# Audio transformer layer: patch embedding, sixteen-head attention, quantised feed-forward

A Trainium2 kernel in raw Bass, and a series of changes to it. Each change is traced through the code, then its result is given.

The kernel handles 448 rows as four tiles of 112 rows: it normalises and embeds the patches, runs sixteen attention heads, then normalises, quantises and applies a feed-forward product. The sync engine issues the loads and stores, the tensor engine accumulates each tile's stream in `acc[t]`, one PSUM bank per tile, and uses four more banks as scratch. The scalar and vector engines evacuate those banks and split fp32 operands into high and low parts, while a `Fori` loop with two buffer slots walks the heads. All ordering between engines is written by hand with semaphores; a load adds 16 on landing and a compute instruction adds 1. At the end each result piece is copied from `acc[t]` to `h_sb` and stored after its copy is signalled.

## The inputs

The reference program's inputs, by name, type and shape:

~~~text
x: float32 [64, 125, 64]
L0_tok_W: float32 [1024, 512]
L0_tok_b: float32 [512]
L0_tok_g1: float32 [1024]
L0_tok_b1: float32 [1024]
L0_tok_g2: float32 [512]
L0_tok_b2: float32 [512]
L0_attn_W_Q: float32 [16, 128, 512]
L0_attn_W_K: float32 [16, 128, 512]
L0_attn_W_V: float32 [16, 128, 512]
L0_attn_W_O: float32 [16, 512, 128]
L0_ffn_weight: float32 [512, 512]
L0_ffn_weight_scale: float32 []
L0_ffn_bias: float32 [512]
~~~

## The kernel

This version passes the check below. Parts that the changes do not touch are left out, as marked.

~~~python
import math
from contextlib import ExitStack
import concourse.bass as bass
from concourse import mybir
ALU = mybir.AluOpType
ACT = mybir.ActivationFunctionType
AX = mybir.AxisListType
F32 = mybir.dt.float32
F32R = mybir.dt.float32r
BF16 = mybir.dt.bfloat16
I32 = mybir.dt.int32
BATCH, PATCHES = 64, 7
ROWS = BATCH * PATCHES
IN_DIM = 1024
D = 512
WARM_START, WARM_NORM, WARM_SCALE = 14, 6, 8
HEADS, E = 16, 128
TILES = 4
TR = ROWS // TILES
KIN = IN_DIM // 128
PIECES = ((0, slice(0, D // 2)), (0, slice(D // 2, D))) + tuple((t, slice(0, D)) for t in range(1, TILES))
RESULTS = tuple((t, slice(0, D)) for t in range(TILES - 1)) + ((TILES - 1, slice(0, D // 2)),
                                                               (TILES - 1, slice(D // 2, D)))
B_LO = 32
TOKW_PIECES = ((0, 2), (2, 4), (4, 6), (6, 8))
KD = D // 128
QKV = 3 * KD * E
WCOLS = QKV + D
SCALE = 1.0 / math.sqrt(E)
LN_EPS, NORM_EPS = 1e-6, 1e-5
ROOTS = {0: LN_EPS, 2 * TILES + 1: NORM_EPS, TILES + 2: LN_EPS, 2 * TILES + 2: NORM_EPS,
# ... lines 32 to 34 left out
QUANTUM_MIN = 1.5 * 2.0 ** (20 - 6)
NEWTON_SCALE = 2.0 ** 26
NEWTON_STEPS = (3.0, 12.0, 768.0)
RSQRT_SEED = float(0x5F3759DF - 2 ** 31)
def audio_tower(nc, patches, tok_w, heads_w, ffn_w, tok_g1, tok_b1, tok_b, tok_g2, tok_b2,
                ffn_scale, ffn_bias, mask, ident, out):
    with ExitStack() as ctx:
        def sb(name, shape, dt=F32):
            return ctx.enter_context(nc.sbuf_tensor(name, shape, dt))
        def sem(name):
            return ctx.enter_context(nc.semaphore(name))
# ... lines 46 to 48 left out
        b1_col = sb("b1_col", [128, KIN])
        tok_b_raw = sb("tok_b_raw", [B_LO + 1, D])
        tok_b_split = sb("tok_b_split", [B_LO + 1, D], F32R)
        ffn_b_raw = sb("ffn_b_raw", [B_LO + 1, D])
        ffn_b_split = sb("ffn_b_split", [B_LO + 1, D], F32R)
        g2_row = sb("g2_row", [TR, D])
        b2_row = sb("b2_row", [TR, D])
# ... lines 56 to 58 left out
        xt = sb("xt", [128, 2, KIN * TR])
        h_sb = sb("h_sb", [TR, TILES, D])
        hn_sb = sb("hn_sb", [TR, TILES, D])
        ht_hi = sb("ht_hi", [128, KD, ROWS], F32R)
# ... lines 63 to 88 left out
        NCOL = 4 * TILES
        LAST = 3 * TILES
# ... lines 91 to 95 left out
        nmr = sb("nmr", [TR, NCOL])
        eps_4 = sb("eps_4", [TR, len(ROOTS)])
        root = sb("root", [TR, len(ROOTS)])
        last_root = sb("last_root", [TR, TILES])
        ones_sb = sb("ones_sb", [TR, TR])
        ones_r = sb("ones_r", [B_LO + 1, TR], F32R)
        tile_max = sb("tile_max", [TR, TILES])
        row_max = sb("row_max", [TR, 1])
# ... lines 104 to 106 left out
        bank = [ctx.enter_context(nc.psum_tensor(f"bank{i}", [128, 512], F32)) for i in range(4)]
        acc = [ctx.enter_context(nc.psum_tensor(f"acc{t}", [128, D], F32)) for t in range(TILES)]
# ... lines 109 to 113 left out
        rows_landed = sem("rows_landed")
        late_landed = sem("late_landed")
        x_landed = [sem(f"x_landed{t}") for t in range(TILES)]
        x0_rest_landed = sem("x0_rest_landed")
        tokw_landed = [sem(f"tokw_landed{i}") for i in range(len(TOKW_PIECES))]
        raw_landed = [sem(f"raw_landed{s}") for s in range(2)]
        ffnw_landed = sem("ffnw_landed")
# ... lines 121 to 143 left out
        s_ps = sem("s_ps")
        s_read = sem("s_read")
        shifted = sem("shifted")
        exp_ok = sem("exp_ok")
        prob_ok = sem("prob_ok")
        pt_ps, pt_ok = sem("pt_ps"), sem("pt_ok")
        vn_ps, vn_ok = sem("vn_ps"), sem("vn_ok")
        z_ps, z_hi_ok, z_lo_ok = sem("z_ps"), sem("z_hi_ok"), sem("z_lo_ok")
        o_ps = sem("o_ps")
        softmax_step = sem("softmax_step")
        ffnw_scaled = sem("ffnw_scaled")
        ffnw_hi_ok = sem("ffnw_hi_ok")
        ffnw_lo_ok = sem("ffnw_lo_ok")
        ones_ok = sem("ones_ok")
        mean_ok = sem("mean_ok")
        magnitude_ok = sem("magnitude_ok")
        centred = sem("centred")
        last_root_ok = sem("last_root_ok")
        row_max_ok = sem("row_max_ok")
        max_ps = sem("max_ps")
        factor_ok = sem("factor_ok")
        quantum_ok = sem("quantum_ok")
        scaled_ok = sem("scaled_ok")
        ffn_b_cleared = sem("ffn_b_cleared")
        ffn_b_hi_ok = sem("ffn_b_hi_ok")
        ffn_b_lo_ok = sem("ffn_b_lo_ok")
        xq_ok = sem("xq_ok")
        xqt_ps = sem("xqt_ps")
        xqt_ok = sem("xqt_ok")
        y_ps = sem("y_ps")
        y_ok = sem("y_ok")
        ht_bank = (bank[0], bank[1], bank[3], bank[3])
        block = ctx.enter_context(nc.Block())
        def flat_ffnw(w):
            return w[:].rearrange("p k n -> p (k n)")
        def loop_heads(eng, step):
            with eng.Fori(0, (HEADS - 2) // 2) as i:
                step(i * 2 + 1, i, 1)
                step(i * 2 + 2, i + 1, 0)
        @block.sync
        def _(sp):
            def load(dst, src, landed):
                sp.dma_start(dst, src).then_inc(landed, 16)
            def load_tokw(i):
                a, b = TOKW_PIECES[i]
                load(tokw_raw[:, a:b, :], tok_w[:, a:b, :], tokw_landed[i])
            for c, landed in ((slice(0, 512), x_landed[0]), (slice(512, IN_DIM), x0_rest_landed)):
                load(x_in[:, 0, c], patches[0][:, c], landed)
            load(ident_sb[:], ident, ident_landed)
            load(g1_col[:], tok_g1, cols_landed)
            load(b1_col[:], tok_b1, cols_landed)
            load(x_in[:, 1, :], patches[1], x_landed[1])
            load_tokw(0)
            load_tokw(1)
            load_tokw(2)
            load(x_in[:, 2, :], patches[2], x_landed[2])
            load_tokw(3)
            load(tok_b_raw[:], tok_b, tok_b_landed)
            load(x_in[:, 3, :], patches[3], x_landed[3])
            load(g2_row[:], tok_g2.to_broadcast([TR, D]), rows_landed)
            load(b2_row[:], tok_b2.to_broadcast([TR, D]), rows_landed)
            load(mask_sb[:], mask, late_landed)
            load(ffn_scale_col[:], ffn_scale.to_broadcast([128, 1]), late_landed)
            sp.wait_ge(ffn_b_cleared, 1)
            for row in (0, B_LO):
                load(ffn_b_raw[row:row + 1, :], ffn_bias, late_landed)
            for s in range(2):
                sp.dma_start(raw[:, s, :], heads_w[s]).then_inc(raw_landed[s], 16)
            sp.dma_start(ffnw_raw[:], ffn_w).then_inc(ffnw_landed, 16)
            def load_head(h, _, s):
                sp.wait_ge(outw_hi_ok, h)
                sp.wait_ge(outw_lo_ok, h)
                sp.dma_start(raw[:, 1 - s, :], heads_w[h + 1]).then_inc(raw_landed[1 - s], 16)
            loop_heads(sp, load_head)
            for i, (t, c) in enumerate(RESULTS):
                sp.wait_ge(y_ok, i + 1)
                sp.dma_start(out[t][:, c], h_sb[:, t, c]).then_inc(out_stored, 16)
            sp.wait_ge(out_stored, 16 * len(RESULTS))
        @block.tensor
        def _(pe):
            def split_product(ps, hi, lo, whi, wlo, first, last):
                nc.tensor.matmul(ps, hi, whi, start=first, stop=False, skip_group_check=True)
                nc.tensor.matmul(ps, hi, wlo, start=False, stop=False, skip_group_check=True)
                return nc.tensor.matmul(ps, lo, whi, start=False, stop=last, skip_group_check=True)
            def keep_warm(n, ps):
                for _ in range(n):
                    nc.tensor.matmul(ps[0:TR, 0:TR], ones_sb[:], ones_sb[:], start=True, stop=True,
                                     skip_group_check=True)
            def keep_warm_wide(n):
                for _ in range(n):
                    nc.tensor.matmul(bank[0][:, 0:ROWS], ones_wide[:, 0:128], ones_wide[:, 0:ROWS], start=True,
                                     stop=True, skip_group_check=True)
            def patch_transposes(t):
                if t == 0:
                    pe.wait_ge(ident_landed, 16)
                    pe.wait_ge(x0_half_normed, 1)
                else:
                    pe.wait_ge(x_normed, t + 1)
                if t >= 2:
# ... lines 243 to 251 left out
            def embed(t, half):
                for k in range(half * KIN // 2, (half + 1) * KIN // 2):
# ... lines 254 to 256 left out
                    pe.wait_ge(xt_ok, KIN * t + k + 1)
                    nc.tensor.matmul(acc[t][0:TR, :], xt[:, t % 2, k * TR:(k + 1) * TR], tokw_raw[:, k, :],
                                     start=(k == 0), stop=False, skip_group_check=True)
                if half == 1:
                    if t == 0:
                        pe.wait_ge(tok_b_lo_ok, 1)
                    nc.tensor.matmul(acc[t][0:TR, :], ones_r[:], tok_b_split[:], start=False, stop=True,
                                     skip_group_check=True).then_inc(tok_ps, 1)
            def stream_transposes(t):
                pe.wait_ge(hn_ok, t + 1)
                if t <= 1:
                    pe.wait_ge(xt_ok, KIN * (TILES - 1))
                if t == 2:
                    pe.wait_ge(xt_ok, KIN * TILES)
                for k in range(KD):
                    last = nc.tensor.transpose(ht_bank[t][:, k * TR:(k + 1) * TR],
                                               hn_sb[:, t, k * 128:(k + 1) * 128], ident_sb[0:TR, 0:TR])
                last.then_inc(ht_ps, 1)
            pe.wait_ge(ones_ok, 3)
            keep_warm(WARM_START, acc[TILES - 1])
            patch_transposes(0)
            for t in range(TILES):
                embed(t, 0)
                if t + 1 < TILES:
                    patch_transposes(t + 1)
                else:
                    stream_transposes(1)
                embed(t, 1)
# ... lines 285 to 288 left out
            def project(which, ps, s, done=None, rows=slice(0, ROWS), chunks=range(KD)):
                for k in chunks:
                    wh, wl = qkvw_hi[s][:, which, k, :], qkvw_lo[s][:, which, k, :]
                    last = split_product(ps[:, rows], wh, wl, ht_hi[:, k, rows], ht_lo[:, k, rows],
                                         k == 0, k == KD - 1)
                if done is not None:
                    last.then_inc(done, 1)
            def project_q(h, s):
                pe.wait_ge(qkvw_hi_ok, h + 1)
                pe.wait_ge(qkvw_lo_ok, h + 1)
                project(0, bank[0], s, q_ps)
            def project_v(h, s):
                pe.wait_ge(q_ok, h + 1)
                project(2, bank[0], s, v_ps)
            def prob_transposes(h):
                pe.wait_ge(prob_ok, h + 1)
                pe.wait_ge(vn_ok, h + 1)
                for t in range(TILES):
                    last = nc.tensor.transpose(bank[3][0:TR, t * TR:(t + 1) * TR], prob[:, t, :],
                                               ident_sb[0:TR, 0:TR])
                last.then_inc(pt_ps, 1)
            def weigh_values(h, b=2):
                pe.wait_ge(pt_ok, h + 1)
                for t in range(TILES):
                    last = nc.tensor.matmul(bank[b][:, t * TR:(t + 1) * TR], v_nat[:, t, :],
                                            prob_t[:, t, :], start=True, stop=True)
                last.then_inc(z_ps, 1)
            def scores(h):
                pe.wait_ge(k_ok, h + 1)
                for t in range(TILES):
                    c = slice(t * TR, (t + 1) * TR)
                    last = nc.tensor.matmul(bank[1][0:TR, c], q_t[:, c], k_t[:, c], start=True, stop=True)
                last.then_inc(s_ps, 1)
            def value_transposes(h):
                pe.wait_ge(vt_ok, h + 1)
                for t in range(TILES):
                    last = nc.tensor.transpose(bank[3][0:TR, t * E:(t + 1) * E],
                                               v_t[:, t * TR:(t + 1) * TR], ident_sb[:])
                last.then_inc(vn_ps, 1)
            def project_out(h, s):
# ... lines 329 to 331 left out
                for t in range(TILES):
                    for w in (outw_hi[s], outw_lo[s]):
                        nc.tensor.matmul(acc[t][0:TR, :], z_hi[:, t, :], w[:], start=False, stop=False,
                                         skip_group_check=True)
                pe.wait_ge(z_lo_ok, h + 1)
                for t in range(TILES):
                    last = nc.tensor.matmul(acc[t][0:TR, :], z_lo[:, t, :], outw_hi[s][:], start=False,
                                            stop=False, skip_group_check=True)
                last.then_inc(o_ps, 1)
            def head_step(h, _, s):
                project_q(h, s)
                pe.wait_ge(s_read, h)
                project(1, bank[1], s, k_ps)
                prob_transposes(h - 1)
                project_v(h, s)
                weigh_values(h - 1)
                scores(h)
                value_transposes(h)
                project_out(h - 1, 1 - s)
# ... lines 351 to 382 left out
            for z, w, after in ((z_hi, outw_hi, prob_transposes), (z_hi, outw_lo, weigh_values),
# ... lines 384 to 386 left out
                for t in range(TILES):
                    last = nc.tensor.matmul(acc[t][0:TR, :], z[:, t, :], w[1 - s][:], start=False, stop=False,
                                            skip_group_check=True)
                if after is prob_transposes:
# ... lines 391 to 397 left out
            for t in range(TILES):
                for z, w in ((z_last_hi, outw_hi), (z_last_hi, outw_lo), (z_last_lo, outw_hi)):
                    if t == 0 and z is z_last_lo:
                        pe.wait_ge(z_lo_ok, h + 1)
                    last = nc.tensor.matmul(acc[t][0:TR, :], z[:, t, :], w[s][:], start=False,
                                            stop=z is z_last_lo, skip_group_check=True)
                last.then_inc(o_ps, 1)
            keep_warm_wide(WARM_NORM)
            pe.wait_ge(ffn_b_lo_ok, 1)
            for t in range(TILES):
                pe.wait_ge(centred, t + 1)
                nc.tensor.matmul(acc[t][0:TR, :], ones_r[:], ffn_b_split[:], start=False, stop=False,
                                 skip_group_check=True)
                keep_warm_wide(1)
# ... lines 412 to 417 left out
            def quantised_transposes(p):
                t, cols = PIECES[p]
                pe.wait_ge(xq_ok, p + 1)
                if p == 3:
                    pe.wait_ge(factor_ok, 1)
                if p >= 4:
                    pe.wait_ge(xqt_ok, p - 3)
                for k in range(cols.start // 128, cols.stop // 128):
                    last = nc.tensor.transpose(bank[(p + 2) % 4][:, k * TR:(k + 1) * TR],
                                               hn_sb[:, t, k * 128:(k + 1) * 128], ident_sb[0:TR, 0:TR])
                last.then_inc(xqt_ps, 1)
            def feed_forward(p):
                t, cols = PIECES[p]
                pe.wait_ge(xqt_ok, p + 1)
                for k in range(cols.start // 128, cols.stop // 128):
                    for w in (ffnw_hi, ffnw_lo):
                        last = nc.tensor.matmul(acc[t][0:TR, :], xq_t[:, t, k * TR:(k + 1) * TR], w[:, k, :],
                                                start=False, stop=(k == KD - 1 and w is ffnw_lo),
                                                skip_group_check=True)
                if k == KD - 1:
                    last.then_inc(y_ps, 1)
            quantised_transposes(0)
            keep_warm(2, bank[0])
# ... lines 441 to 450 left out
        def _(act):
            def hi_part(dst, src):
                return nc.scalar.copy(dst, src)
            def take_root(c):
                i = list(ROOTS).index(c)
                act.wait_ge(variance_ok, i + 1)
                act.wait_ge(eps_ok, len(ROOTS))
                nc.scalar.activation(root[:, i:i + 1], moments[:, c, 1:2], ACT.Sqrt, bias=eps_4[:, i:i + 1],
                                     scale=4.0).then_inc(root_ok, 1)
            def normalise(t, c=slice(0, IN_DIM)):
                act.wait_ge(x_scaled, t + 1)
                nc.scalar.activation(x_in[:, t, c], x_in[:, t, c], ACT.Identity, bias=nmr[:, t:t + 1],
                                     scale=rstd[:, t:t + 1]).then_inc(x_normed, 1)
            def patch_evacuate(t):
                for half in range(2):
                    act.wait_ge(xt_ps, 2 * t + half + 1)
                    if t >= 2 and half == 0:
                        act.wait_ge(tok_ps, t - 1)
                    for k in range(half * KIN // 2, (half + 1) * KIN // 2):
                        nc.scalar.activation(xt[:, t % 2, k * TR:(k + 1) * TR],
                                             bank[2 * (t % 2) + half][:, k % 4 * TR:(k % 4 + 1) * TR],
                                             ACT.Identity, bias=b1_col[:, k:k + 1],
                                             scale=g1_col[:, k:k + 1]).then_inc(xt_ok, 1)
            def normalise_stream(t):
                c = 2 * TILES + t
                act.wait_ge(hn_scaled, t + 1)
                act.wait_ge(h_ok, t + 1)
                nc.scalar.activation(hn_sb[:, t, :], acc[t][0:TR, :], ACT.Identity, bias=nmr[:, c:c + 1],
                                     scale=rstd[:, c:c + 1]).then_inc(hn_ok, 1)
            def stream_evacuate(t):
                act.wait_ge(ht_ps, t + 1)
                hi_part(ht_hi[:, :, t * TR:(t + 1) * TR],
                        ht_bank[t][:, 0:KD * TR].rearrange("p (k r) -> p k r", k=KD)).then_inc(ht_hi_ok, 1)
            def split_qkv(h, r, s):
                act.wait_ge(raw_landed[s], (r + 1) * 16)
                hi_part(qkvw_hi[s][:].rearrange("p a k e -> p (a k e)"),
                        raw[:, s, 0:QKV]).then_inc(qkvw_hi_ok, 1)
            def split_out(h, s):
                hi_part(outw_hi[s][:], raw[:, s, QKV:WCOLS]).then_inc(outw_hi_ok, 1)
            take_root(0)
            normalise(0, slice(IN_DIM // 2, IN_DIM))
            act.wait_ge(cols_landed, 32)
            patch_evacuate(0)
            normalise(1)
            act.wait_ge(tok_b_landed, 16)
            hi_part(tok_b_split[:], tok_b_raw[:]).then_inc(tok_b_hi_ok, 1)
            patch_evacuate(1)
            normalise(2)
            normalise(3)
            patch_evacuate(2)
            split_qkv(0, 0, 0)
            split_qkv(1, 0, 1)
            split_out(0, 0)
            normalise_stream(0)
            patch_evacuate(3)
            act.wait_ge(late_landed, 64)
            hi_part(ffn_b_split[:], ffn_b_raw[:]).then_inc(ffn_b_hi_ok, 1)
            take_root(2 * TILES + 1)
            stream_evacuate(0)
            normalise_stream(1)
            take_root(TILES + 2)
            stream_evacuate(1)
            take_root(2 * TILES + 2)
            normalise_stream(2)
            stream_evacuate(2)
            take_root(TILES + 3)
            take_root(2 * TILES + 3)
            stream_evacuate(3)
            nc.scalar.activation(root[:, 0:1], eps_4[:, 0:1], ACT.Exp)
            def exponentiate(h):
                act.wait_ge(shifted, h + 1)
                nc.scalar.activation(prob[:], prob[:], ACT.Exp).then_inc(exp_ok, 1)
            def copy_probs(h):
                act.wait_ge(pt_ps, h + 1)
                nc.scalar.copy(prob_t[:].rearrange("p t r -> p (t r)"),
                               bank[3][0:TR, 0:ROWS]).then_inc(pt_ok, 1)
            def copy_q(h):
                act.wait_ge(q_ps, h + 1)
                nc.scalar.copy(q_t[:], bank[0][:, 0:ROWS]).then_inc(q_ok, 1)
            def copy_k(h):
                act.wait_ge(k_ps, h + 1)
                nc.scalar.copy(k_t[:], bank[1][:, 0:ROWS]).then_inc(k_ok, 1)
            def copy_v(h, b=0):
                act.wait_ge(v_ps, h + 1)
                nc.scalar.copy(v_t[:], bank[b][:, 0:ROWS]).then_inc(vt_ok, 1)
            def copy_v_rows(h):
                act.wait_ge(vn_ps, h + 1)
                nc.scalar.copy(v_nat[:].rearrange("p t e -> p (t e)"), bank[3][0:TR, :]).then_inc(vn_ok, 1)
            def values_hi(h, z_hi=z_hi, b=2):
                act.wait_ge(z_ps, h + 1)
                hi_part(z_hi[:].rearrange("p t r -> p (t r)"), bank[b][:, 0:ROWS]).then_inc(z_hi_ok, 1)
            def head_step(h, r, s):
                exponentiate(h - 1)
                act.wait_ge(o_ps, h)
                split_out(h, s)
                copy_q(h)
                act.wait_ge(v_ps, h)
                split_qkv(h + 1, r if s == 0 else r + 1, 1 - s)
                copy_k(h)
                copy_probs(h - 1)
                copy_v(h)
                values_hi(h - 1)
                copy_v_rows(h)
# ... lines 554 to 574 left out
            for t in range(TILES):
                act.wait_ge(mean_ok, t + 1)
                nc.scalar.activation(hn_sb[:, t, :], acc[t][0:TR, :], ACT.Identity,
                                     bias=moments[:, LAST + t, 0:1], scale=-1.0).then_inc(centred, 1)
            act.wait_ge(mean_ok, TILES)
            nc.scalar.activation(last_root[:], moments[:, LAST:LAST + TILES, 1], ACT.Sqrt, bias=eps_4[:, 1:2],
                                 scale=4.0).then_inc(last_root_ok, 1)
            def quantised_evacuate(p):
                t, c = PIECES[p]
                c = slice(c.start // 128 * TR, c.stop // 128 * TR)
                act.wait_ge(xqt_ps, p + 1)
                hi_part(xq_t[:, t, c], bank[(p + 2) % 4][:, c]).then_inc(xqt_ok, 1)
            def take_quantum(p):
                t, c = PIECES[p]
                nc.scalar.activation(quantum[:, t, c], hn_sb[:, t, c], ACT.Abs,
                                     scale=q_factor_20[:, t:t + 1]).then_inc(quantum_ok, 1)
            def scale_tile(p):
                t, c = PIECES[p]
                nc.scalar.mul(y_sb[:, t, c], hn_sb[:, t, c], q_factor[:, t:t + 1]).then_inc(scaled_ok, 1)
            act.wait_ge(centred, TILES)
            act.wait_ge(factor_ok, 1)
            take_quantum(0)
            take_quantum(1)
            act.wait_ge(factor_ok, 2)
            take_quantum(2)
            scale_tile(2)
            quantised_evacuate(0)
            quantised_evacuate(1)
            take_quantum(3)
            scale_tile(3)
            quantised_evacuate(2)
            take_quantum(4)
            scale_tile(4)
            quantised_evacuate(3)
            quantised_evacuate(4)
        @block.vector
        def _(dve):
            steps = [0]
            def mark(ins):
                steps[0] += 1
                ins.then_inc(dve_step, 1)
                return steps[0]
            def need(step):
                dve.wait_ge(dve_step, step)
            def link(ins):
                need(mark(ins))
            def lo_part(dst, src, hi):
                return nc.vector.tensor_tensor(dst, src, hi.bitcast(F32), ALU.subtract)
            def moments_of(c, parts, rest_landed=None):
                for i, p in enumerate(parts):
                    if i == 1 and rest_landed is not None:
                        dve.wait_ge(rest_landed, 16)
                    last = nc.vector.bn_stats(stats[:, c, i, :], p)
                link(last)
                aggregate = nc.vector.bn_aggr(moments[:, c, :], stats[:, c, 0:len(parts), :])
                if c not in ROOTS:
                    return mark(aggregate)
                aggregate.then_inc(variance_ok, 1)
            def need_moments(c, step):
                if c in ROOTS:
                    dve.wait_ge(variance_ok, list(ROOTS).index(c) + 1)
                else:
                    need(step)
            def rsqrt_from_root(c, between=None):
# ... lines 639 to 652 left out
            def rsqrt(columns, moments_step, between=None):
                if len(columns) == 1 and columns[0][0] in ROOTS:
                    need_moments(columns[0][0], moments_step)
                    return rsqrt_from_root(columns[0][0], between)
                done = {c: moments_step for c, _ in columns}
                for i in range(2 + 2 * len(NEWTON_STEPS)):
                    for c, eps in columns:
                        v, y, n = vscaled[:, c:c + 1], rstd[:, c:c + 1], newton[:, c:c + 1]
                        need(done[c])
                        if i == 0:
                            ins = nc.vector.tensor_scalar(v, moments[:, c, 1:2], eps, NEWTON_SCALE,
                                                          ALU.add, ALU.mult)
                        elif i == 1:
                            ins = nc.vector.tensor_scalar(y.bitcast(I32), v.bitcast(I32), -0.5, RSQRT_SEED,
                                                          ALU.mult, ALU.add)
                        elif i % 2 == 0:
                            ins = nc.vector.tensor_scalar(n, y, y, v, ALU.mult, ALU.mult)
                        else:
                            ins = nc.vector.scalar_tensor_tensor(out=y, in0=n, scalar=NEWTON_STEPS[i // 2 - 1],
                                                                 in1=y, op0=ALU.subtract, op1=ALU.mult)
                        done[c] = mark(ins)
                    if between is not None:
                        between(i)
                return max(done.values())
            def negative_mean_scaled(c):
                return nc.vector.scalar_tensor_tensor(out=nmr[:, c:c + 1], in0=moments[:, c, 0:1],
                                                      scalar=-1.0, in1=rstd[:, c:c + 1],
                                                      op0=ALU.mult, op1=ALU.mult)
            def patch_moments(t):
                dve.wait_ge(x_landed[t], 16)
                return moments_of(t, [x_in[:, t, i * 512:(i + 1) * 512] for i in range(IN_DIM // 512)],
                                  x0_rest_landed if t == 0 else None)
            def stream_lo(t):
                dve.wait_ge(ht_hi_ok, t + 1)
                c = slice(t * TR, (t + 1) * TR)
                lo_part(ht_lo[:, :, c], ht_bank[t][:, 0:KD * TR].rearrange("p (k r) -> p k r", k=KD),
                        ht_hi[:, :, c]).then_inc(ht_lo_ok, 1)
            stream_step = {}
            def stream_norms(t, own, between=None, patch=None):
                columns, step = [], 0
                if t is not None:
                    c = TILES + t
                    dve.wait_ge(tok_ps, t + 1)
                    step = moments_of(c, [acc[t][0:TR, :]])
                    need_moments(c, step)
                    centred_step = mark(nc.vector.scalar_tensor_tensor(
                        out=h_sb[:, t, :], in0=acc[t][0:TR, :], scalar=moments[:, c, 0:1], in1=g2_row[:],
                        op0=ALU.subtract, op1=ALU.mult))
                    columns.append((c, LN_EPS))
# ... lines 702 to 711 left out
                    negative_mean_scaled(2 * TILES + own).then_inc(hn_scaled, 1)
                elif own is not None:
                    p = 2 * TILES + own
                    nc.vector.tensor_scalar(hn_sb[:, own, :], acc[own][0:TR, :], moments[:, p, 0:1],
                                            rstd[:, p:p + 1], ALU.subtract, ALU.mult).then_inc(hn_ok, 1)
                if t is not None:
                    need(centred_step)
                    nc.vector.scalar_tensor_tensor(out=acc[t][0:TR, :], in0=h_sb[:, t, :],
                                                   scalar=rstd[:, c:c + 1], in1=b2_row[:],
                                                   op0=ALU.mult, op1=ALU.add).then_inc(h_ok, 1)
                if t is not None:
                    dve.wait_ge(h_ok, t + 1)
                    stream_step[t] = moments_of(2 * TILES + t, [acc[t][0:TR, :]])
            def split_qkv(h, s):
                dve.wait_ge(qkvw_hi_ok, h + 1)
                lo_part(qkvw_lo[s][:].rearrange("p a k e -> p (a k e)"), raw[:, s, 0:QKV],
                        qkvw_hi[s][:].rearrange("p a k e -> p (a k e)")).then_inc(qkvw_lo_ok, 1)
            def split_out(h, s):
                dve.wait_ge(outw_hi_ok, h + 1)
                lo_part(outw_lo[s][:], raw[:, s, QKV:WCOLS], outw_hi[s][:]).then_inc(outw_lo_ok, 1)
            nc.vector.memset(ones_sb[:], 1.0).then_inc(ones_ok, 1)
            nc.vector.memset(ones_r[:].bitcast(F32), 1.0).then_inc(ones_ok, 1)
            nc.vector.memset(ones_wide[:], 1.0).then_inc(ones_ok, 1)
            nc.vector.memset(ffn_b_raw[:], 0.0).then_inc(ffn_b_cleared, 1)
            for i, eps in enumerate(ROOTS.values()):
                nc.vector.memset(eps_4[:, i:i + 1], 4.0 * eps).then_inc(eps_ok, 1)
            need(rsqrt([(0, LN_EPS)], patch_moments(0)))
            negative_mean_scaled(0).then_inc(x_scaled, 1)
            nc.vector.tensor_scalar(x_in[:, 0, 0:IN_DIM // 2], x_in[:, 0, 0:IN_DIM // 2], moments[:, 0, 0:1],
                                    rstd[:, 0:1], ALU.subtract, ALU.mult).then_inc(x0_half_normed, 1)
            need(rsqrt([(1, LN_EPS)], patch_moments(1)))
            negative_mean_scaled(1).then_inc(x_scaled, 1)
            def bias_lo():
                b = slice(B_LO, B_LO + 1)
                dve.wait_ge(tok_b_hi_ok, 1)
                lo_part(tok_b_split[b], tok_b_raw[b], tok_b_split[b]).then_inc(tok_b_lo_ok, 1)
            need(rsqrt([(2, LN_EPS)], patch_moments(2), between=lambda i: bias_lo() if i == 5 else None))
            negative_mean_scaled(2).then_inc(x_scaled, 1)
            dve.wait_ge(rows_landed, 32)
            stream_norms(0, None, patch=(3, patch_moments(3)))
            stream_norms(1, 0)
            stream_norms(None, 1, between=lambda i: split_qkv(0, 0) if i == 0 else None)
            stream_norms(2, None, between=lambda i: stream_lo(0) if i == 0 else None)
            stream_norms(None, 2)
            stream_lo(1)
            stream_norms(3, None, between=lambda i: stream_lo(2) if i == 0 else None)
            stream_norms(None, 3)
            stream_lo(3)
            flat = prob[:].rearrange("p t r -> p (t r)")
            def over_keys(col):
                return col[:, :, None].to_broadcast([TR, TILES, TR])
            def softmax_shift(h):
                dve.wait_ge(s_ps, h + 1)
                nc.vector.scalar_tensor_tensor(out=flat, in0=bank[1][0:TR, 0:ROWS], scalar=SCALE,
                                               in1=mask_sb[:], op0=ALU.mult, op1=ALU.add).then_inc(s_read, 1)
                dve.wait_ge(s_read, h + 1)
                nc.vector.tensor_reduce(smax[:], prob[:], AX.X, ALU.max).then_inc(softmax_step, 1)
                dve.wait_ge(softmax_step, h * 3 + 1)
                nc.vector.tensor_tensor(prob[:], prob[:], over_keys(smax), ALU.subtract).then_inc(shifted, 1)
            def softmax_scale(h):
                dve.wait_ge(exp_ok, h + 1)
                nc.vector.tensor_reduce(ssum[:], prob[:], AX.X, ALU.add).then_inc(softmax_step, 1)
                dve.wait_ge(softmax_step, h * 3 + 2)
                nc.vector.reciprocal(srec[:], ssum[:]).then_inc(softmax_step, 1)
                dve.wait_ge(softmax_step, h * 3 + 3)
                nc.vector.tensor_tensor(prob[:], prob[:], over_keys(srec), ALU.mult).then_inc(prob_ok, 1)
            def values_lo(h, z_hi=z_hi, z_lo=z_lo, b=2):
                dve.wait_ge(z_hi_ok, h + 1)
                lo_part(z_lo[:].rearrange("p t r -> p (t r)"), bank[b][:, 0:ROWS],
                        z_hi[:].rearrange("p t r -> p (t r)")).then_inc(z_lo_ok, 1)
            def head_step(h, r, s):
                softmax_shift(h - 1)
                softmax_scale(h - 1)
                split_out(h, s)
                split_qkv(h + 1, 1 - s)
                values_lo(h - 1)
            split_out(0, 0)
            split_qkv(1, 1)
            loop_heads(dve, head_step)
            h, s = HEADS - 1, (HEADS - 1) % 2
            softmax_shift(h - 1)
            split_out(h, s)
            softmax_scale(h - 1)
            dve.wait_ge(ffnw_landed, 16)
            dve.wait_ge(late_landed, 64)
            nc.vector.tensor_scalar(flat_ffnw(ffnw_raw), flat_ffnw(ffnw_raw), ffn_scale_col[:], None,
                                    ALU.mult).then_inc(ffnw_scaled, 1)
            dve.wait_ge(pt_ps, h)
            softmax_shift(h)
            softmax_scale(h)
            values_lo(h - 1)
            b = slice(B_LO, B_LO + 1)
            dve.wait_ge(ffn_b_hi_ok, 1)
            lo_part(ffn_b_split[b], ffn_b_raw[b], ffn_b_split[b]).then_inc(ffn_b_lo_ok, 1)
            dve.wait_ge(ffnw_hi_ok, 1)
            lo_part(flat_ffnw(ffnw_lo), flat_ffnw(ffnw_raw), flat_ffnw(ffnw_hi)).then_inc(ffnw_lo_ok, 1)
            values_lo(h, z_last_hi, z_last_lo, 0)
            def magnitude(t):
                dve.wait_ge(centred, t + 1)
                nc.vector.tensor_reduce(tile_max[:, t:t + 1], hn_sb[:, t, :], AX.X, ALU.max,
                                        apply_absolute_value=True).then_inc(magnitude_ok, 1)
            def last_moments(t):
                need(taken[t])
                nc.vector.bn_aggr(moments[:, LAST + t, :], stats[:, LAST + t, 0:1, :]).then_inc(mean_ok, 1)
            taken = {}
            for t in range(TILES):
                dve.wait_ge(o_ps, HEADS + t + 1)
                taken[t] = mark(nc.vector.bn_stats(stats[:, LAST + t, 0, :], acc[t][0:TR, :]))
                if t >= 1:
                    last_moments(t - 1)
# ... lines 822 to 852 left out
            def scale_first_tile(c):
                link(nc.vector.tensor_scalar(y_sb[:, 0, c], hn_sb[:, 0, c], q_factor[:, 0:1], None, ALU.mult))
            def add_quantum(p):
                t, c = PIECES[p]
                dve.wait_ge(quantum_ok, p + 1)
                if p >= 2:
                    dve.wait_ge(scaled_ok, p - 1)
                summed[p] = mark(nc.vector.scalar_tensor_tensor(
                    out=y_sb[:, t, c], in0=quantum[:, t, c], scalar=QUANTUM_MIN, in1=y_sb[:, t, c],
                    op0=ALU.max, op1=ALU.add))
            def take_quantum_off(p):
                t, c = PIECES[p]
                need(summed[p])
                nc.vector.scalar_tensor_tensor(out=hn_sb[:, t, c], in0=quantum[:, t, c], scalar=QUANTUM_MIN,
                                               in1=y_sb[:, t, c], op0=ALU.max, op1=ALU.subtract,
                                               reverse1=True).then_inc(xq_ok, 1)
            for p in range(2):
                scale_first_tile(PIECES[p][1])
                add_quantum(p)
                take_quantum_off(p)
            for p in range(2, len(PIECES)):
                add_quantum(p)
                take_quantum_off(p)
            for t, c in RESULTS:
                dve.wait_ge(y_ps, t + 1)
                nc.vector.tensor_copy(h_sb[:, t, c], acc[t][0:TR, c]).then_inc(y_ok, 1)
def kernel(**inputs):
    import numpy as _np
    import concourse.bacc as _bacc
    from concourse import mybir as _mybir
    from concourse.bass_utils import run_bass_kernel_spmd as _run
    a = {k: _np.asarray(v) for k, v in inputs.items()}
    c = _np.ascontiguousarray
    x = a["x"]
    def chunked(w):
        return w.reshape(w.shape[0] // 128, 128, w.shape[1]).transpose(1, 0, 2)
    def head_in(w):
        return w.reshape(HEADS, E, KD, 128).transpose(0, 3, 2, 1).reshape(HEADS, 128, KD * E)
    heads = _np.concatenate([head_in(a["L0_attn_W_Q"]), head_in(a["L0_attn_W_K"]),
                             head_in(a["L0_attn_W_V"]), a["L0_attn_W_O"].transpose(0, 2, 1)], axis=2)
    r = _np.arange(TR)
    own = (r[:, None] // PATCHES) == (r[None, :] // PATCHES)
    later = r[None, :] > r[:, None]
    mask = _np.where(own, _np.where(later, -1e9, 0.0), -1e30).astype(_np.float32)
    tok_b = _np.zeros((B_LO + 1, D), dtype=_np.float32)
    tok_b[0] = tok_b[B_LO] = a["L0_tok_b"].reshape(D)
    arrays = {
        "patches": c(x[:, :PATCHES * 16, :]).reshape(TILES, TR, IN_DIM),
        "tok_w": c(chunked(a["L0_tok_W"])),
        "heads_w": c(heads),
        "ffn_w": c(chunked(a["L0_ffn_weight"].T)),
        "tok_g1": c(a["L0_tok_g1"].reshape(KIN, 128).T),
        "tok_b1": c(a["L0_tok_b1"].reshape(KIN, 128).T),
        "tok_b": tok_b,
        "tok_g2": a["L0_tok_g2"].reshape(1, D),
        "tok_b2": a["L0_tok_b2"].reshape(1, D),
        "ffn_scale": a["L0_ffn_weight_scale"].reshape(1, 1),
        "ffn_bias": a["L0_ffn_bias"].reshape(1, D),
        "mask": c(_np.tile(mask, (1, TILES))),
        "ident": _np.eye(128, dtype=_np.float32),
    }
    nc = _bacc.Bacc("TRN2", target_bir_lowering=False, num_devices=1)
    args = [nc.dram_tensor(n, v.shape, _mybir.dt.from_np(v.dtype), kind="ExternalInput").ap()
            for n, v in arrays.items()]
    out = nc.dram_tensor("out", (TILES, TR, D), _mybir.dt.float32, kind="ExternalOutput").ap()
    audio_tower(nc, *args, out)
    res = _run(nc, [arrays], core_ids=[0])
    return res.results[0]["out"].reshape(BATCH, PATCHES, D)
~~~

## The check

Each version is built for the chip and then run in the instruction-level simulator with its race detector on. The run must end, and the outputs must be finite and agree with the reference within bounds. A version can fail by a data race (a PSUM bank conflict among them), a semaphore race, a deadlock, NaN or inf, wrong values, a read of memory that it has not written, or a refusal by the build. The simulator fills memory that was never written with NaN and refuses most reads of bytes that still belong to an earlier tile.

## Change 1, to the kernel above

~~~diff
--- before.py
+++ after.py
@@ -164,7 +164,6 @@
         factor_ok = sem("factor_ok")
         quantum_ok = sem("quantum_ok")
         scaled_ok = sem("scaled_ok")
-        ffn_b_cleared = sem("ffn_b_cleared")
         ffn_b_hi_ok = sem("ffn_b_hi_ok")
         ffn_b_lo_ok = sem("ffn_b_lo_ok")
         xq_ok = sem("xq_ok")
@@ -172,6 +171,7 @@
         xqt_ok = sem("xqt_ok")
         y_ps = sem("y_ps")
         y_ok = sem("y_ok")
+        y_last_ok = sem("y_last_ok")
         ht_bank = (bank[0], bank[1], bank[3], bank[3])
         block = ctx.enter_context(nc.Block())
         def flat_ffnw(w):
@@ -204,9 +204,7 @@
             load(b2_row[:], tok_b2.to_broadcast([TR, D]), rows_landed)
             load(mask_sb[:], mask, late_landed)
             load(ffn_scale_col[:], ffn_scale.to_broadcast([128, 1]), late_landed)
-            sp.wait_ge(ffn_b_cleared, 1)
-            for row in (0, B_LO):
-                load(ffn_b_raw[row:row + 1, :], ffn_bias, late_landed)
+            load(ffn_b_raw[:], ffn_bias, late_landed)
             for s in range(2):
                 sp.dma_start(raw[:, s, :], heads_w[s]).then_inc(raw_landed[s], 16)
             sp.dma_start(ffnw_raw[:], ffn_w).then_inc(ffnw_landed, 16)
@@ -216,7 +214,10 @@
                 sp.dma_start(raw[:, 1 - s, :], heads_w[h + 1]).then_inc(raw_landed[1 - s], 16)
             loop_heads(sp, load_head)
             for i, (t, c) in enumerate(RESULTS):
-                sp.wait_ge(y_ok, i + 1)
+                if i < len(RESULTS) - 1:
+                    sp.wait_ge(y_ok, i + 1)
+                else:
+                    sp.wait_ge(y_last_ok, 1)
                 sp.dma_start(out[t][:, c], h_sb[:, t, c]).then_inc(out_stored, 16)
             sp.wait_ge(out_stored, 16 * len(RESULTS))
         @block.tensor
@@ -503,7 +504,7 @@
             split_out(0, 0)
             normalise_stream(0)
             patch_evacuate(3)
-            act.wait_ge(late_landed, 64)
+            act.wait_ge(late_landed, 48)
             hi_part(ffn_b_split[:], ffn_b_raw[:]).then_inc(ffn_b_hi_ok, 1)
             take_root(2 * TILES + 1)
             stream_evacuate(0)
@@ -607,6 +608,9 @@
             scale_tile(4)
             quantised_evacuate(3)
             quantised_evacuate(4)
+            t, c = RESULTS[-1]
+            act.wait_ge(y_ps, t + 1)
+            nc.scalar.copy(h_sb[:, t, c], acc[t][0:TR, c]).then_inc(y_last_ok, 1)
         @block.vector
         def _(dve):
             steps = [0]
@@ -732,7 +736,6 @@
             nc.vector.memset(ones_sb[:], 1.0).then_inc(ones_ok, 1)
             nc.vector.memset(ones_r[:].bitcast(F32), 1.0).then_inc(ones_ok, 1)
             nc.vector.memset(ones_wide[:], 1.0).then_inc(ones_ok, 1)
-            nc.vector.memset(ffn_b_raw[:], 0.0).then_inc(ffn_b_cleared, 1)
             for i, eps in enumerate(ROOTS.values()):
                 nc.vector.memset(eps_4[:, i:i + 1], 4.0 * eps).then_inc(eps_ok, 1)
             need(rsqrt([(0, LN_EPS)], patch_moments(0)))
@@ -793,7 +796,7 @@
             split_out(h, s)
             softmax_scale(h - 1)
             dve.wait_ge(ffnw_landed, 16)
-            dve.wait_ge(late_landed, 64)
+            dve.wait_ge(late_landed, 48)
             nc.vector.tensor_scalar(flat_ffnw(ffnw_raw), flat_ffnw(ffnw_raw), ffn_scale_col[:], None,
                                     ALU.mult).then_inc(ffnw_scaled, 1)
             dve.wait_ge(pt_ps, h)
@@ -873,7 +876,7 @@
             for p in range(2, len(PIECES)):
                 add_quantum(p)
                 take_quantum_off(p)
-            for t, c in RESULTS:
+            for t, c in RESULTS[:-1]:
                 dve.wait_ge(y_ps, t + 1)
                 nc.vector.tensor_copy(h_sb[:, t, c], acc[t][0:TR, c]).then_inc(y_ok, 1)
 def kernel(**inputs):
@@ -896,6 +899,8 @@
     mask = _np.where(own, _np.where(later, -1e9, 0.0), -1e30).astype(_np.float32)
     tok_b = _np.zeros((B_LO + 1, D), dtype=_np.float32)
     tok_b[0] = tok_b[B_LO] = a["L0_tok_b"].reshape(D)
+    ffn_b = _np.zeros((B_LO + 1, D), dtype=_np.float32)
+    ffn_b[0] = ffn_b[B_LO] = a["L0_ffn_bias"].reshape(D)
     arrays = {
         "patches": c(x[:, :PATCHES * 16, :]).reshape(TILES, TR, IN_DIM),
         "tok_w": c(chunked(a["L0_tok_W"])),
@@ -907,7 +912,7 @@
         "tok_g2": a["L0_tok_g2"].reshape(1, D),
         "tok_b2": a["L0_tok_b2"].reshape(1, D),
         "ffn_scale": a["L0_ffn_weight_scale"].reshape(1, 1),
-        "ffn_bias": a["L0_ffn_bias"].reshape(1, D),
+        "ffn_bias": ffn_b,
         "mask": c(_np.tile(mask, (1, TILES))),
         "ident": _np.eye(128, dtype=_np.float32),
     }
~~~

The change fills `ffn_b_raw` with one load of a host-padded array, lowers both `late_landed` waits to 48, and moves the last result's copy from the vector to the scalar engine under `y_last_ok`. Two things are to be checked: whether 48 is the full count of all loads on `late_landed`, and whether the last half of `h_sb` has one writer, ordered after `y_ps` and before its store.

`load` adds 16 to its semaphore. The sync block now issues three loads on `late_landed`, for `mask_sb`, `ffn_scale_col` and `ffn_b_raw`, so 3 × 16 = 48 is the full count, and both waits ask for it.

`RESULTS` has five entries: tiles 0 to 2 whole, then tile 3 as columns 0:256 and 256:512. The vector loop over `RESULTS[:-1]` copies the first four. The fifth result is copied only by the scalar engine, after `y_ps` reaches 4, and its store waits for `y_last_ok`. Both places hold.

The source of the copies decides. The vector engine's fourth copy also waits for `y_ps` at 4 and reads `acc[3][0:112, 0:256]`, while the scalar copy reads `acc[3][0:112, 256:512]`. `acc[3]` holds 512 fp32 per partition, 2,048 bytes, which is one bank. One increment releases both copies, and the vector copy signals only `y_ok`, on which the sync engine waits. The Trainium skill, "PSUM — Partial Sum Buffer", forbids two engines in one bank and quadrant at once, reads at disjoint columns included. These two reads are unordered and collide.

Verdict: it fails with a data race.

Result: the version failed with a data race.

~~~text
PsumBankConflict: PSUM bank conflict (core 0): Activation READ(acc3) and the earlier DVE READ(acc3) both use PSUM bank 7, partitions 0-31, and nothing orders them: the earlier instruction is DVE instruction #318 and engine Activation is only synchronized with DVE instructions through #314. Two engines may not access one 2048-byte PSUM bank within the same 32-partition quadrant at the same time, reads included and whether or not their bytes overlap (here partitions 0-111 on DVE and 0-111 on Activation): the bank is one single-ported RAM per partition and the hardware does not arbitrate. On trn2 the NEFF runs to completion and NRT reports TRAINIUM_NC_ERROR_TYPE_PSUM_COLLISION (NRT_EXEC_COMPLETED_WITH_ERR, code 1004), a colliding read can return corrupted data and a colliding Activation or DVE write is mostly dropped; measured for every pairing of a PE write, an Activation read or write and a DVE read or write in one block, clean across quadrants and across banks. Order the two with a semaphore wait, or put them on different banks. (neuron-cc's scheduler fences such pairs, in a pass concourse does not run; Tile serializes the accesses to each PSUM bank.)
[cut]
~~~

## Change 2, to the kernel above

~~~diff
--- before.py
+++ after.py
@@ -793,7 +793,7 @@
             split_out(h, s)
             softmax_scale(h - 1)
             dve.wait_ge(ffnw_landed, 16)
-            dve.wait_ge(late_landed, 64)
+            dve.wait_ge(late_landed, 48)
             nc.vector.tensor_scalar(flat_ffnw(ffnw_raw), flat_ffnw(ffnw_raw), ffn_scale_col[:], None,
                                     ALU.mult).then_inc(ffnw_scaled, 1)
             dve.wait_ge(pt_ps, h)
~~~

The change lowers the vector engine's wait on `late_landed` before the scaling of `ffnw_raw` from 64 to 48, while four loads still increment that semaphore. Two things are to be checked: whether `ffn_scale_col` is certain to have landed before the `tensor_scalar` reads it, and whether the vector engine's later read of `ffn_b_raw` is ordered after both bias row loads through `ffn_b_hi_ok`.

Four loads add 16 each to `late_landed`: `mask_sb`, `ffn_scale_col` and two rows of `ffn_b_raw`, 64 in all. A count of 48 alone would not show which loads had landed. The scalar engine, however, still runs `act.wait_ge(late_landed, 64)`, and `stream_evacuate(0)` and `stream_evacuate(1)` follow it there, each adding 1 to `ht_hi_ok`. The Trainium skill, "PSUM — Partial Sum Buffer", gives ScalarE and VectorE strict FIFO queues.

On the vector engine `stream_lo(1)` stands ahead of the head loop and executes `dve.wait_ge(ht_hi_ok, t + 1)`, which is 2. Passing it means that the scalar engine has seen 64. The lowered wait comes later on the same queue, finds the full count already reached, and `ffn_scale_col` has landed before `tensor_scalar` reads it.

The low part of the bias reads `ffn_b_raw[b]` after `dve.wait_ge(ffn_b_hi_ok, 1)`. That increment belongs to `hi_part`, which itself stands behind the wait for 64, so both row loads precede the vector read.

Verdict: it passes the check.

Result: the version passed the check.

## Change 3, on top of change 2

~~~diff
--- before.py
+++ after.py
@@ -204,9 +204,7 @@
             load(b2_row[:], tok_b2.to_broadcast([TR, D]), rows_landed)
             load(mask_sb[:], mask, late_landed)
             load(ffn_scale_col[:], ffn_scale.to_broadcast([128, 1]), late_landed)
-            sp.wait_ge(ffn_b_cleared, 1)
-            for row in (0, B_LO):
-                load(ffn_b_raw[row:row + 1, :], ffn_bias, late_landed)
+            load(ffn_b_raw[:], ffn_bias, late_landed)
             for s in range(2):
                 sp.dma_start(raw[:, s, :], heads_w[s]).then_inc(raw_landed[s], 16)
             sp.dma_start(ffnw_raw[:], ffn_w).then_inc(ffnw_landed, 16)
@@ -503,7 +501,7 @@
             split_out(0, 0)
             normalise_stream(0)
             patch_evacuate(3)
-            act.wait_ge(late_landed, 64)
+            act.wait_ge(late_landed, 48)
             hi_part(ffn_b_split[:], ffn_b_raw[:]).then_inc(ffn_b_hi_ok, 1)
             take_root(2 * TILES + 1)
             stream_evacuate(0)
@@ -732,7 +730,6 @@
             nc.vector.memset(ones_sb[:], 1.0).then_inc(ones_ok, 1)
             nc.vector.memset(ones_r[:].bitcast(F32), 1.0).then_inc(ones_ok, 1)
             nc.vector.memset(ones_wide[:], 1.0).then_inc(ones_ok, 1)
-            nc.vector.memset(ffn_b_raw[:], 0.0).then_inc(ffn_b_cleared, 1)
             for i, eps in enumerate(ROOTS.values()):
                 nc.vector.memset(eps_4[:, i:i + 1], 4.0 * eps).then_inc(eps_ok, 1)
             need(rsqrt([(0, LN_EPS)], patch_moments(0)))
@@ -896,6 +893,8 @@
     mask = _np.where(own, _np.where(later, -1e9, 0.0), -1e30).astype(_np.float32)
     tok_b = _np.zeros((B_LO + 1, D), dtype=_np.float32)
     tok_b[0] = tok_b[B_LO] = a["L0_tok_b"].reshape(D)
+    ffn_b = _np.zeros((B_LO + 1, D), dtype=_np.float32)
+    ffn_b[0] = ffn_b[B_LO] = a["L0_ffn_bias"].reshape(D)
     arrays = {
         "patches": c(x[:, :PATCHES * 16, :]).reshape(TILES, TR, IN_DIM),
         "tok_w": c(chunked(a["L0_tok_W"])),
@@ -907,7 +906,7 @@
         "tok_g2": a["L0_tok_g2"].reshape(1, D),
         "tok_b2": a["L0_tok_b2"].reshape(1, D),
         "ffn_scale": a["L0_ffn_weight_scale"].reshape(1, 1),
-        "ffn_bias": a["L0_ffn_bias"].reshape(1, D),
+        "ffn_bias": ffn_b,
         "mask": c(_np.tile(mask, (1, TILES))),
         "ident": _np.eye(128, dtype=_np.float32),
     }
~~~

The change replaces the memset of `ffn_b_raw` and its two row loads with one load of a host-padded bias array, and lowers the scalar engine's `late_landed` wait to 48. Two things are to be checked: whether the single load writes every row of `ffn_b_raw` that `hi_part` reads, and whether 48 is the full count of the loads that increment `late_landed`.

`ffn_b_raw` is `[B_LO + 1, D]`, 33 rows of 512. The host builds `ffn_b` with the same shape, fills it with zeros and puts the bias in rows 0 and `B_LO` = 32. `load(ffn_b_raw[:], ffn_bias, late_landed)` covers all 33 rows, so `hi_part(ffn_b_split[:], ffn_b_raw[:])` reads loaded bytes only. Rows 1 to 31 are zero as the memset left them, which matters because `ones_r` sums every row in the bias product. With the memset gone, this load is the buffer's writer, and both the memset's `ffn_b_cleared` increment and the sync engine's wait for it leave together.

The loads counted on `late_landed` are now `mask_sb`, `ffn_scale_col` and `ffn_b_raw`: 3 × 16 = 48. The scalar engine's wait for 48 therefore passes only when all three have landed in full, whatever order they finish in. The vector engine's wait before `tensor_scalar` already asks for 48 in the version it starts from, so it too matches the full count, and neither wait asks for more than the loads supply.

Verdict: it passes the check.

Result: the version passed the check.

## Change 4, on top of change 3

~~~diff
--- before.py
+++ after.py
@@ -164,7 +164,6 @@
         factor_ok = sem("factor_ok")
         quantum_ok = sem("quantum_ok")
         scaled_ok = sem("scaled_ok")
-        ffn_b_cleared = sem("ffn_b_cleared")
         ffn_b_hi_ok = sem("ffn_b_hi_ok")
         ffn_b_lo_ok = sem("ffn_b_lo_ok")
         xq_ok = sem("xq_ok")
@@ -172,6 +171,7 @@
         xqt_ok = sem("xqt_ok")
         y_ps = sem("y_ps")
         y_ok = sem("y_ok")
+        y_last_ok = sem("y_last_ok")
         ht_bank = (bank[0], bank[1], bank[3], bank[3])
         block = ctx.enter_context(nc.Block())
         def flat_ffnw(w):
@@ -214,7 +214,10 @@
                 sp.dma_start(raw[:, 1 - s, :], heads_w[h + 1]).then_inc(raw_landed[1 - s], 16)
             loop_heads(sp, load_head)
             for i, (t, c) in enumerate(RESULTS):
-                sp.wait_ge(y_ok, i + 1)
+                if i < len(RESULTS) - 1:
+                    sp.wait_ge(y_ok, i + 1)
+                else:
+                    sp.wait_ge(y_last_ok, 1)
                 sp.dma_start(out[t][:, c], h_sb[:, t, c]).then_inc(out_stored, 16)
             sp.wait_ge(out_stored, 16 * len(RESULTS))
         @block.tensor
@@ -605,6 +608,9 @@
             scale_tile(4)
             quantised_evacuate(3)
             quantised_evacuate(4)
+            t, c = RESULTS[-1]
+            act.wait_ge(y_ps, t + 1)
+            nc.scalar.copy(h_sb[:, t, c], acc[t][0:TR, c]).then_inc(y_last_ok, 1)
         @block.vector
         def _(dve):
             steps = [0]
~~~

The change removes the `ffn_b_cleared` semaphore, adds a scalar-engine copy of the last entry of `RESULTS` into `h_sb`, and makes the last store wait on `y_last_ok`. Two things are to be checked: whether every write to that half of `h_sb` is ordered against the others and before the store, and whether no remaining instruction uses `ffn_b_cleared`.

`RESULTS[-1]` is tile 3, columns 256:512. The vector loop is still `for t, c in RESULTS:`, so its fifth `tensor_copy` reads `acc[3][0:112, 256:512]` and writes `h_sb[:, 3, 256:512]`. The new `nc.scalar.copy` reads and writes exactly the same ranges. Each waits for `y_ps` at 4, so one increment releases the vector engine's tile 3 copies and the scalar copy alike. The vector copies signal `y_ok`, which the sync engine awaits, and the scalar copy follows its `y_ps` wait directly. Nothing orders the two engines' copies.

A PSUM bank admits one engine per 32-partition quadrant at a time, reads included, and `acc[3]` is 2,048 bytes per partition, a single bank. The two reads collide there. The unordered double write of `h_sb` is a second fault, as is a store that waits for `y_last_ok` and not the fifth `y_ok`. The bank is met first, because a copy reads its source before it writes.

For `ffn_b_cleared`, the version it starts from has already dropped the memset's increment and the sync engine's wait, so deleting the declaration is harmless.

Verdict: it fails with a data race.

Result: the version failed with a data race.

~~~text
PsumBankConflict: PSUM bank conflict (core 0): Activation READ(acc3) and the earlier DVE READ(acc3) both use PSUM bank 7, partitions 0-31, and nothing orders them: the earlier instruction is DVE instruction #319 and engine Activation is only synchronized with DVE instructions through #314. Two engines may not access one 2048-byte PSUM bank within the same 32-partition quadrant at the same time, reads included and whether or not their bytes overlap (here partitions 0-111 on DVE and 0-111 on Activation): the bank is one single-ported RAM per partition and the hardware does not arbitrate. On trn2 the NEFF runs to completion and NRT reports TRAINIUM_NC_ERROR_TYPE_PSUM_COLLISION (NRT_EXEC_COMPLETED_WITH_ERR, code 1004), a colliding read can return corrupted data and a colliding Activation or DVE write is mostly dropped; measured for every pairing of a PE write, an Activation read or write and a DVE read or write in one block, clean across quadrants and across banks. Order the two with a semaphore wait, or put them on different banks. (neuron-cc's scheduler fences such pairs, in a pass concourse does not run; Tile serializes the accesses to each PSUM bank.)
[cut]
~~~

## Change 5, to the kernel above

~~~diff
--- before.py
+++ after.py
@@ -503,7 +503,7 @@
             split_out(0, 0)
             normalise_stream(0)
             patch_evacuate(3)
-            act.wait_ge(late_landed, 64)
+            act.wait_ge(late_landed, 48)
             hi_part(ffn_b_split[:], ffn_b_raw[:]).then_inc(ffn_b_hi_ok, 1)
             take_root(2 * TILES + 1)
             stream_evacuate(0)
~~~

The change lowers the scalar engine's wait on `late_landed` before the `hi_part` copy of `ffn_b_raw` from 64 to 48, with four loads still counted on that semaphore. Two things are to be checked: whether both bias rows of `ffn_b_raw` have landed before `hi_part` reads them, and whether `softmax_shift`, which has no load wait of its own, reads `mask_sb` only after its load.

The sync block issues `mask_sb`, `ffn_scale_col` and two rows of `ffn_b_raw` on `late_landed`, 16 each, 64 in all. `hi_part(ffn_b_split[:], ffn_b_raw[:])` reads all 33 rows, rows 0 and `B_LO` among them. The Trainium skill, "DMA: Bandwidth & Descriptors", states that completion is not FIFO per issuing engine and that an intermediate count does not tell which bytes have landed. With 64 expected, `act.wait_ge(late_landed, 48)` can pass on the mask, the scale and either row. The wait does not determine which load satisfied it, and the race lies there.

`softmax_shift(0)` runs inside the head loop, ahead of `dve.wait_ge(late_landed, 64)`. One cover for `mask_sb` was the scalar engine's wait, passed on through `ht_hi_ok` to `stream_lo(1)`. This place is met later, because the scalar wait stands ahead of that whole chain.

Verdict: it fails with a semaphore race.

Result: the version failed with a semaphore race.

~~~text
SemaphoreRace: Activation (I-797) waits for semaphore $106 late_landed >= 48, which can be met by SP (I-70) (incremented it to 48) and also by SP (I-71) (incremented it to 64): on hardware the wait may pass after either.
~~~
